# Setup phase reworked: the k_stack fill is split, the zero fill is delayed, and filler matmuls run on TensorE between the start steps

A Trainium2 kernel in raw Bass, reviewed for correctness before it was run.

## The reference

~~~python
import numpy as np
import jax
import jax.numpy as jnp
def _softmax(x, axis=-1):
    return jax.nn.softmax(x, axis=axis)
def _gelu(x):
    return jax.nn.gelu(x, approximate=True)
def _silu(x):
    return jax.nn.silu(x)
def _sigmoid(x):
    return jax.nn.sigmoid(x)
def _layernorm(x, axis=-1, eps=1e-05):
    m = jnp.mean(x, axis=axis, keepdims=True)
    v = jnp.var(x, axis=axis, keepdims=True)
    return (x - m) / jnp.sqrt(v + eps)
def _scatter_add(tgt, idx, src, axis=0):
    return tgt.at[idx].add(src)
def _segment_sum(src, seg, n):
    return jax.ops.segment_sum(src, seg, n)
kernel_name = 'mk_adaln_d1_jaxref_r4_70e246'
def setup_inputs(seed: int=0):
    np.random.seed(seed)
    _w = jnp.asarray
    def _L0_attn_setup():
        import jax, jax.numpy as jnp
        import numpy as np
        N_HEADS = 16
        D_MODEL = 256
        SEQ_LEN = 512
        BATCH = 4
        key = jax.random.key(seed)
        k1, k2, k3 = jax.random.split(key, 3)
        std = 1.0 / np.sqrt(D_MODEL)
        x = jax.random.normal(k1, (BATCH, SEQ_LEN, D_MODEL), dtype=jnp.float32)
        w_qkv = std * jax.random.normal(k2, (D_MODEL, 3 * D_MODEL), dtype=jnp.float32)
        w_o = std * jax.random.normal(k3, (D_MODEL, D_MODEL), dtype=jnp.float32)
        return {'x': x, 'w_qkv': w_qkv, 'w_o': w_o}
    _L0_attn_in = _L0_attn_setup()
    def _L0_ffn_setup():
        import jax, jax.numpy as jnp
        import numpy as np
        N_EXPERTS = 8
        TOP_K = 2
        D_MODEL = 256
        HIDDEN = 1024
        ROUTED_H = 256
        BATCH, SEQ = (2, 1024)
        key = jax.random.key(seed)
        ks = jax.random.split(key, 8)
        std = 0.02
        return {'x': jax.random.normal(ks[0], (BATCH, SEQ, D_MODEL), dtype=jnp.float32), 'w12': std * jax.random.normal(ks[1], (N_EXPERTS, 2 * ROUTED_H, D_MODEL), dtype=jnp.float32), 'w3': std * jax.random.normal(ks[2], (N_EXPERTS, D_MODEL, ROUTED_H), dtype=jnp.float32), 'shared_w1': std * jax.random.normal(ks[3], (HIDDEN, D_MODEL), dtype=jnp.float32), 'shared_w2': std * jax.random.normal(ks[4], (HIDDEN, D_MODEL), dtype=jnp.float32), 'shared_w3': std * jax.random.normal(ks[5], (D_MODEL, HIDDEN), dtype=jnp.float32), 'router_w': std * jax.random.normal(ks[6], (N_EXPERTS, D_MODEL), dtype=jnp.float32), 'expert_bias': jnp.zeros((N_EXPERTS,), dtype=jnp.float32)}
    _L0_ffn_in = _L0_ffn_setup()
    _L0_c = _w((lambda *s: np.random.randn(*s).astype(np.float32) * 0.05)(8, 256))
    _L0_wmod = _w((lambda *s: np.random.randn(*s).astype(np.float32) * 0.05)(256, 6 * 256) * 256 ** (-0.5))
    _d = {'L0_attn_x': _L0_attn_in['x'], 'L0_attn_w_qkv': _L0_attn_in['w_qkv'], 'L0_attn_w_o': _L0_attn_in['w_o'], 'L0_ffn_w12': _L0_ffn_in['w12'], 'L0_ffn_w3': _L0_ffn_in['w3'], 'L0_ffn_shared_w1': _L0_ffn_in['shared_w1'], 'L0_ffn_shared_w2': _L0_ffn_in['shared_w2'], 'L0_ffn_shared_w3': _L0_ffn_in['shared_w3'], 'L0_ffn_router_w': _L0_ffn_in['router_w'], 'L0_ffn_expert_bias': _L0_ffn_in['expert_bias'], 'L0_c': _L0_c, 'L0_wmod': _L0_wmod}
    _x0 = _d['L0_attn_x']
    _d['L0_attn_x'] = jax.random.normal(jax.random.fold_in(jax.random.key(seed), 1), (8, 1024, 256), dtype=_x0.dtype)
    del _x0
    return _d
def reference(L0_attn_x, L0_attn_w_qkv, L0_attn_w_o, L0_ffn_w12, L0_ffn_w3, L0_ffn_shared_w1, L0_ffn_shared_w2, L0_ffn_shared_w3, L0_ffn_router_w, L0_ffn_expert_bias, L0_c, L0_wmod):
    def _L0_attn_ref(x, w_qkv, w_o):
        import jax, jax.numpy as jnp
        import numpy as np
        N_HEADS = 16
        D_MODEL = 256
        SEQ_LEN = 512
        BATCH = 4
        *lead, seq_len, d_model = x.shape
        head_dim = d_model // N_HEADS
        qkv = x @ w_qkv
        qkv = qkv.reshape(*qkv.shape[:-1], N_HEADS, 3 * head_dim)
        qkv = jnp.einsum('...Thd->...hTd', qkv)
        q, k, v = jnp.split(qkv, 3, axis=-1)
        scores = jnp.einsum('...hqd,...hkd->...hqk', q, k) / np.sqrt(d_model).astype(x.dtype)
        causal = jnp.tri(seq_len, dtype=bool)
        scores = jnp.where(causal, scores, jnp.asarray(-1e+30, dtype=scores.dtype))
        attn = jax.nn.softmax(scores, axis=-1)
        out = jnp.einsum('...hqk,...hkd->...qhd', attn, v)
        out = out.reshape(*out.shape[:-2], d_model)
        return out @ w_o
    def _L0_ffn_ref(x, w12, w3, shared_w1, shared_w2, shared_w3, router_w, expert_bias):
        import jax, jax.numpy as jnp
        import numpy as np
        N_EXPERTS = 8
        TOP_K = 2
        D_MODEL = 256
        HIDDEN = 1024
        ROUTED_H = 256
        BATCH, SEQ = (2, 1024)
        b, s, d = x.shape
        xf = x.reshape(-1, d)
        shared = jax.nn.silu(xf @ shared_w1.T) * (xf @ shared_w2.T) @ shared_w3.T
        scores = jax.nn.sigmoid(xf @ router_w.T)
        _, top_idx = jax.lax.top_k(scores + expert_bias, TOP_K)
        mask = jax.nn.one_hot(top_idx, N_EXPERTS, dtype=xf.dtype).sum(axis=-2)
        gates = scores * mask
        h12 = jnp.einsum('td,ehd->teh', xf, w12)
        h1, h2 = jnp.split(h12, 2, axis=-1)
        h = jax.nn.silu(h1) * h2 * gates[:, :, None]
        routed = jnp.einsum('teh,edh->td', h, w3)
        return (shared + routed).reshape(b, s, d)
    x = L0_attn_x
    mod = (_silu(L0_c) @ L0_wmod).reshape(L0_c.shape[0], 6, 1, -1)
    sa, ca, ga, sb, cb, gb = (mod[:, 0], mod[:, 1], mod[:, 2], mod[:, 3], mod[:, 4], mod[:, 5])
    ga = (2 * (ga >= 0) - 1) * jnp.maximum(jnp.abs(ga), 0.25)
    gb = (2 * (gb >= 0) - 1) * jnp.maximum(jnp.abs(gb), 0.25)
    h = _layernorm(x, axis=-1) * (1 + ca) + sa
    x = x + ga * _L0_attn_ref(h, L0_attn_w_qkv, L0_attn_w_o)
    h = _layernorm(x, axis=-1) * (1 + cb) + sb
    x = x + gb * _L0_ffn_ref(h, L0_ffn_w12, L0_ffn_w3, L0_ffn_shared_w1, L0_ffn_shared_w2, L0_ffn_shared_w3, L0_ffn_router_w, L0_ffn_expert_bias)
    return x
_drawn_inputs = setup_inputs
def setup_inputs(seed=0):
    import zlib
    import numpy as np
    out = dict(_drawn_inputs(seed))
    spreads = {'L0_ffn_expert_bias': (0.0, 0.8)}
    factors = {'L0_ffn_w12': 8.0,
     'L0_ffn_w3': 8.0,
     'L0_ffn_shared_w1': 6.794,
     'L0_ffn_shared_w2': 6.728,
     'L0_ffn_shared_w3': 6.709,
     'L0_ffn_router_w': 8.0}
    for name, (base, spread) in spreads.items():
        noise = np.random.default_rng([zlib.crc32(name.encode()), seed]).standard_normal(out[name].shape)
        drawn = base * np.exp(spread * noise) if base else spread * noise
        out[name] = jnp.asarray(drawn.astype(out[name].dtype))
    for name, factor in factors.items():
        out[name] = (out[name] * factor).astype(out[name].dtype)
    return out
~~~

## The kernel before

This version passed the check below.

Parts that the change does not touch are left out, as marked.

~~~python
from contextlib import ExitStack
import concourse.bass as bass
from concourse import mybir
ALU = mybir.AluOpType
ACT = mybir.ActivationFunctionType
AX = mybir.AxisListType
F32 = mybir.dt.float32
U32 = mybir.dt.uint32
I32 = mybir.dt.int32
BF16 = mybir.dt.bfloat16
F16 = mybir.dt.float16
P = 128
B, T, D = 8, 1024, 256
NH, HD = 16, 16
NT, NF = T // P, D // P
GH = 4
NG = NH // GH
VW = HD + 1
NE, RH, SH = 8, 256, 1024
NS = SH // RH
EPS = 1e-5
SCALE = 1.0 / 16.0
NEG = -1e30
Q_PART = (0, 0, 1)
K_PART = (0, 1, 0)
KS = HD * len(Q_PART)
SHIFT = 2
QK_SCALE = 16.0
SHIFT_UNIT = 4096.0
ROW_HALF = 64
PAIRS = GH // 2
QC = 256
NQ = T // QC
UNIT = [(g, c, kt) for g in range(NG) for c in range(NQ) for kt in range(2 * c + 2)]
SLOTS = len(UNIT)
GROUP = SLOTS // NG
STEPS = NG * NQ
STEP_END = [max(t for t, (g, c, _) in enumerate(UNIT) if g * NQ + c == n) for n in range(STEPS)]
DIAGS = 2 * STEPS
RING = 8
LAG = 4
SEG = {0: 0, 2: 1, 1: 2, 5: 3, 6: 4, 4: 5, 3: 6, 7: 7}
MAX_CHUNKS = (
# ... lines 44 to 53 left out
NCH = len(MAX_CHUNKS)
MASKED = [i for i, (pieces, _) in enumerate(MAX_CHUNKS) if any(k0 + nk == (qt + 1) * P for qt, k0, nk, _ in pieces)]
MAXES = PAIRS * NCH
TOPK = 2
ROWS = 256
RT = ROWS // P
ROUND = (B - 2, 2)
LIST = B * T + ROWS
IDLE = NE * LIST
LIST_ROWS = IDLE + ROWS
ALL_TILES = (B * T * TOPK + NE * (ROWS - 1)) // ROWS
FULL_TILES = -((NE * (ROWS - 1) - ROUND[0] * T * TOPK) // ROWS)
TILES = (FULL_TILES, ALL_TILES - FULL_TILES)
SIX_DONE = (ROUND[0] * T * TOPK + NE * (ROWS - 1)) // ROWS
SCORE_AT, ID_AT = 2 * D, 2 * D + 2 * NE
RW = ID_AT + 2
ORDER = [(r, i) for r in range(2) for i in range(TILES[r])]
W_SCALE = 64.0
W_PART, A_PART = (0, 1, 0), (0, 0, 1)
UW = NF * 2 * RH + 2 * D
UPS = 2 * NS * 2
DOWNS = NT
TAIL = (
# ... lines 77 to 83 left out
SPILL = (
    (4, "up", -2), (12, "up", -1), (15, "down", -4), (17, "down", -3), (18, "down", -2), (19, "down", -1), (27, "store", -1),
)
TAIL_OF_LAST = (
# ... lines 88 to 95 left out
HEAD = (
# ... lines 97 to 99 left out
ALWAYS = (
    (14, "qk", 2), (34, "qk", 3), (75, "load_x", 0), (70, "load_gates"),
)
EARLY = 2
FIRST_SENT = 4
# ... lines 105 to 115 left out
UNITS_OF_W = NS + NE
FIRST = (
# ... lines 118 to 123 left out
LAST = (
# ... lines 125 to 128 left out
SPILL_OF_LAST = (
    (4, "up", -2), (12, "up", -1), (15, "down", -4), (17, "down", -3), (18, "down", -2), (19, "down", -1), (27, "store", -1),
)
SECOND = (
# ... lines 133 to 141 left out
TABLES = {"first": (FIRST,), "second": (SECOND,), "loop": (SPILL, TAIL, HEAD, ALWAYS), "last": (SPILL_OF_LAST, TAIL_OF_LAST, LAST), "end": ()}
TABLES = {v: tuple(by_slot(x) for x in tables) for v, tables in TABLES.items()}
END_BEGIN = [
# ... lines 145 to 148 left out
END_TAIL = [
# ... lines 150 to 155 left out
END_FFN = []
# ... lines 157 to 159 left out
LATE_FFN = len(END_FFN) - 7
FFN_FROM = 52
LATE_LOW = 11
FFN_AT = [FFN_FROM + n * (ALL_TILES - FFN_FROM) // LATE_FFN for n in range(LATE_FFN)]
OUT_EARLY = 2 * ROUND[0]
OUT_AT = [SIX_DONE + 2 + m for m in range(OUT_EARLY)]
OUT_MADE = [at + 2 if at + 2 < ALL_TILES - 2 else ALL_TILES - 1 for at in OUT_AT[:-1]] + [ALL_TILES]
MAX_SLOTS = 14
NORMALISE_AT = 7
# ... lines 169 to 176 left out
PARTS_OF = {"up": 6, "down": 3}
# ... lines 178 to 257 left out
BODY = {"first": (True, False, False, True), "second": (True, True, False, True), "loop": (True, True, True, True),
        "last": (True, True, True, False), "end": (False, True, True, False)}
WORK = {v: work(v) for v in BODY}
WORK["start"] = [("turn", 0), ("turn", 1), ("qk", 0), ("qk", 1), ("v", 0), ("v", 1)]
WORK["start"] += [("max", 0, p) for p in range(MAXES)] + [("max_turn", 0)]
BUFFERS = 3
BUSY = {"scores": 4, "values": 8, "max": 5, "up": 6, "down": 13, "op": 46, "ot": 14, "ln": 18, "router": 9, "turn": 14,
        "qk": 46, "v": 46, "turn_out": 5, "max_turn": 8, "rank": 4, "count": 1, "mods": 60, "xr": 9, "tup": 28, "ty": 15}
READ = {"scores": 15, "max": 18, "up": 13, "down": 7, "op": 17, "ot": 15, "ln": 15, "router": 6, "turn": 17,
        "qk": 30, "v": 17, "max_turn": 14, "rank": 6, "count": 4, "mods": 16, "xr": 18, "tup": 18, "ty": 9}
READ_MASKED = 20
READER = {"op": "rest", "ln": "low", "rank": "place", "count": "lengths"}
RINGED = tuple(READ)
LAST_USES = {("scores", SLOTS - BUFFERS + i): i for i in range(BUFFERS)}
def use_of(step):
    return step[:3] if step[0] == "max" else step[:2]
def buffers(v, was):
    now, free, owner, took, after = 0, [0] * BUFFERS, list(was), {}, {}
    closed = set(was)
    for kind, *at in WORK[v]:
        for of, reader in READER.items():
            if reader == kind and (of, at[0]) in took:
                free[took[(of, at[0])]] = now + READ[of]
                closed.add((of, at[0]))
        use = use_of((kind, *at))
        if kind in RINGED and use not in took:
            open_ = [i for i in range(BUFFERS) if owner[i] in closed]
            i = min(open_, key=lambda i: (max(free[i], now), free[i], i))
            if use in LAST_USES:
                i = LAST_USES[use]
                assert i in open_, use
            now = max(now, free[i])
            took[use], after[use], owner[i] = i, (owner[i], owner[i] in took), use
        now += BUSY.get(kind, 0)
        if kind in RINGED and kind not in READER and (kind not in PARTS_OF or at[1] == PARTS_OF[kind] - 1):
            free[took[use]] = now + (READ_MASKED if kind == "max" and at[1] % NCH in MASKED else READ[kind])
            closed.add(use)
    return took, after, tuple(owner)
USES, AFTER, LEFT = {}, {}, {None: (None,) * BUFFERS}
BEFORE = {"start": None, "first": "start", "second": "first", "loop": "second", "last": "loop", "end": "last"}
for v in BEFORE:
    USES[v], AFTER[v], LEFT[v] = buffers(v, LEFT[BEFORE[v]])
assert LEFT["loop"] == LEFT["second"]
DVE_SETUP = 20
DVE_FIRST = 43
DVE_SECOND = 85
DVE_LOOP = 85
DVE_LAST = 104
POOL_SET = 15 + 2 * NE
def adaln_layer(nc, x, w_qk, w_v, w_o, ffn_w, router_w, bias, c_t, w_mod, out):
    gates_dram = nc.dram_tensor("gates", [B, 4 * D], F32).ap()
    gb_dram = nc.dram_tensor("gb", [1, B * D], F32).ap()
    sum_dram = [nc.dram_tensor(f"sum{p}", [B * T + ROWS, D], F32).ap() for p in range(2)]
    list_dram = nc.dram_tensor("lists", [LIST_ROWS, RW // 2], F32).ap()
    ffn_parts = nc.dram_tensor("ffn_parts", [NE, P, 2 * UW], F16).ap()
    x_v = x.rearrange("b (t p) d -> b p t d", p=P)
    base_v = sum_dram[0][0:B * T, :].rearrange("(b t p) d -> b p t d", b=B, p=P)
    sum_v = [x[0:B * T, :].rearrange("(b p t) d -> b p t d", b=B, p=P) for x in sum_dram]
    spare_v = [x[B * T:, :].rearrange("(t p) d -> p t d", p=P) for x in sum_dram]
    out_v = out.rearrange("b (p t) d -> b p t d", p=P)
    own_v = [x[(B - 1) * T:B * T, :].rearrange("(t p) d -> p t d", p=P) for x in sum_dram]
    own_out = out[B - 1].rearrange("(t p) d -> p t d", p=P)
    with ExitStack() as ctx:
        def sb(name, shape, dt):
            return ctx.enter_context(nc.sbuf_tensor(name, shape, dt))
        def psum(name, shape, dt):
            return ctx.enter_context(nc.psum_tensor(name, shape, dt))
        def sem(name):
            return ctx.enter_context(nc.semaphore(name))
        arena = sb("arena", [P, 2 * NG * PAIRS * T + RING * 2 * GH * QC], F16)
        parts = sb("parts", [P, 2, 2, T], F16)
        rows16 = sb("rows16", [P, NT, RW], F16)
# ... lines 330 to 339 left out
        o_raw = sb("o_raw", [P, 2, QC], F32)
        wqk_sb = sb("wqk_sb", [P, 2, NG, NF, P], F16)
        wv_sb = sb("wv_sb", [P, 2, NF, D], F16)
        wo_sb = sb("wo_sb", [P, NF, D], F32)
# ... lines 344 to 488 left out
        block = ctx.enter_context(nc.Block())
        def past(count):
            return not isinstance(count, int) or count > 0
        def at_unit(b, t):
# ... lines 493 to 513 left out
        ADDED = 16 * RT
        STACK = 16 * 4 * len(Q_PART)
        SHIFTED = 16 * 2
        PADS_OUT = 16 * (NE + 1)
        LISTED = 16 * TOPK * NT // 2
# ... lines 519 to 522 left out
        ZEROED = 16 * (B + 3)
        @block.sync
        def _(sp):
# ... lines 526 to 534 left out
            def stack(hb, g, many=2 * len(Q_PART)):
                sp.wait_ge(part_low, at_group(hb, g))
                for s in range(2):
                    for i in range(len(Q_PART))[:max(0, many - s * len(Q_PART))]:
                        to, of = slice(ROW_HALF * s + HD * i, ROW_HALF * s + HD * i + HD), HD * PAIRS * s
                        sp.dma_start(q_stack[to, g, :, :], parts[of:of + HD * PAIRS, g % 2, Q_PART[i], :]).then_inc(stacked[g], 16)
                        sp.dma_start(k_stack[to, g, :, :], parts[64 + of:64 + of + HD * PAIRS, g % 2, K_PART[i], :]).then_inc(stacked[g], 16)
            def shift(b, g):
                sp.wait_ge(rows_ready, at_group(b, g))
# ... lines 544 to 548 left out
            def fetch(e):
                g = ((e + 1) * 2 * UW - 1) // (2 * PAIRS * T)
                sp.wait_ge(exp_done, at_unit(B - 1, min(g, NG - 1) * GROUP + GROUP - 1))
                sp.wait_ge(expert_stored[e % 2], 16 * (e // 2 + 1))
                if g >= NG:
# ... lines 554 to 708 left out
        def _(pool):
# ... lines 710 to 724 left out
            gp.memset(max_part[:, :, :, :], NEG).then_inc(pool_set, 1)
            pool.wait_ge(pool_set, 11 + 2 * NE)
            gp.affine_select(tri[:, :], tri[:, :], [[1, P]], ALU.is_ge, 0.0, -1, -1).then_inc(pool_set, 1)
            gp.affine_select(ident[:, :], ident[:, :], [[-1, P]], ALU.not_equal, 1.0, 0, 1).then_inc(pool_set, 1)
            gp.affine_select(mask[:, 512 - P:], mask[:, 512 - P:], [[-1, P]], ALU.is_ge, NEG, 0, 1).then_inc(pool_set, 1)
            pool.wait_ge(pool_set, 14 + 2 * NE)
            gp.tensor_copy(ident_b[:, :], ident[:, :]).then_inc(pool_set, 1)
            def select(b, t):
                _, c, kt = UNIT[t]
                lo = P * (kt - 2 * c)
                pool.wait_ge(exp_done, at_unit(b, t))
                p = probs[:, t % RING, :].rearrange("p (j n) -> p j n", j=GH)[:, :, lo:lo + P]
                gp.affine_select(p, p, [[0, GH], [1, P]], ALU.is_ge, 0.0, 0, -1).then_inc(masked, 1)
            def inverse_std(to, of, minus_half, added, count, done):
                gp.tensor_scalar(of, of, EPS, None, ALU.add).then_inc(added, 1)
                pool.wait_ge(added, count)
                gp.tensor_tensor(to, of, minus_half, ALU.pow).then_inc(done, 1)
            def head_low(hb, v, i):
                pool.wait_ge(feat1_whole, at_half(hb, i))
                pool.wait_ge(feat1_ready, at_half(hb, i))
                gp.tensor_tensor(feat1_parts[:, 1, i, :], whole1(v, i), feat1_parts[:, 0, i, :], ALU.subtract).then_inc(feat1_low, 1)
            def norm1_inverse(hb):
                pool.wait_ge(var1_ready, at_half(hb, 1))
                inverse_std(rstd[:, 1, :], mean_var[:, :, 1], root[:, :], eps1_added, hb + 1, inv1_ready)
            def norm2_inverse(f, h):
                pool.wait_ge(var2_ready, at_half(f, h))
                t = slice(4 * h, 4 * h + 4)
                inverse_std(rstd[:, 0, t], mean_var[:, t, 1], root[:, t], eps2_added, at_half(f, h), inv2_ready)
            def row_halves(f, h):
                pool.wait_ge(row_high, at_half(f, h))
                t = slice(4 * h, 4 * h + 4)
                gp.tensor_tensor(rows16[:, t, D:2 * D], norm[:, t, :], rows16[:, t, 0:D], ALU.subtract).then_inc(row_low, 1)
            def row_rest(f, h):
                pool.wait_ge(chosen_ready, at_half(f, h))
                t = slice(4 * h, 4 * h + 4)
                gp.tensor_copy(row_scores[:, t, :], score[:, t, :]).then_inc(row_known, 1)
                gp.tensor_copy(row_ids[:, t, :], ids[:, bass.ds(f, 1), t].rearrange("p o t -> p t o")).then_inc(row_known, 1)
            def scatter(f, m):
                h = m // 4
                if m % 4 == 0:
                    pool.wait_ge(slots_ready, at_half(f, h))
                    pool.wait_ge(row_known, f * 4 + (2 * h + 2))
                    pool.wait_ge(row_low, at_half(f, h))
                for n in range(2 * m, 2 * m + 2):
                    gp.indirect_dma_start(list_dram, bass.IndirectOffsetOnAxis(ap=slot_now[:, n % TOPK, n // TOPK:n // TOPK + 1], axis=0),
                                          rows32[:, n // TOPK, :], None).then_inc(listed_done, 16)
            def make_pads():
                pool.wait_ge(listed_done, 2 * B * LISTED)
                gp.memset(pad_rows, 0.0).then_inc(pads_made, 1)
                pool.wait_ge(pads_made, 1)
                gp.tensor_copy(row_ids[:, 0:RT, :], pad_ids[:, :].unsqueeze(2)).then_inc(pads_made, 1)
            def add_tile(i):
                pool.wait_ge(part_done, 16 * 2 * B)
                pool.wait_ge(zeroed, ZEROED)
                pool.wait_ge(y_ready, at_tile(i))
                if i >= 2:
                    sums_of(pool, i - 2)
# ... lines 782 to 784 left out
            def low(f, k):
                pool.wait_ge(hidden_high, at_up(f, k))
                gp.tensor_tensor(hidden[:, 1, k % 8, :], silu_h[:, k % 2, :], hidden[:, 0, k % 8, :], ALU.subtract).then_inc(hidden_low, 1)
            def scale_x(f, h):
                pool.wait_ge(norm2_ready, at_half(f, h))
                x = x_sb[:, 4 * h:4 * h + 4, :]
                gp.tensor_tensor(x, x, gates[:, 1, :].unsqueeze(1).to_broadcast([P, 4, D]), ALU.mult).then_inc(x_scaled, 1)
            def move_v(b):
                pool.wait_ge(values_done, at_unit(b, -1))
                pool.wait_ge(v_ready, at_half(b, 1))
                to = v_sb[:, :, (NH - GH) * VW:NH * VW].rearrange("p t (h d) -> p t h d", d=VW)[:, :, :, 0:HD]
                gp.tensor_copy(to, v_last[:, :, :].rearrange("p t (h d) -> p t h d", d=HD)).then_inc(v_moved, 1)
# ... lines 797 to 801 left out
                        select(b, at[0])
                    elif kind == "normalise" and at[0] == 0:
                        if tail:
                            move_v(b)
                    elif kind == "var":
                        norm2_inverse(f, at[0])
                    elif kind == "norm1":
                        norm1_inverse(b + 1)
                    elif kind == "turn":
                        head_low(b + 1, v, at[0])
                    elif kind == "halves":
                        row_halves(f, at[0])
                    elif kind == "route":
                        row_rest(f, at[0])
                    elif kind == "pads":
                        make_pads()
                    elif kind == "ty":
                        add_tile(at[0])
                    elif kind == "scatter":
                        scatter(f, at[0])
                    elif kind == "hid" and (v != "end" or at[0] < LATE_LOW):
                        low(f, at[0])
                    elif kind == "ln":
                        scale_x(f, at[0])
            for _ in range(2):
                pool.sem_inc(hidden_low, 1)
            norm1_inverse(0)
            gp.memset(zeros, 0.0).then_inc(zeros_made, 1)
            batch(0, "first")
            batch(1, "second")
            for b in range(2, B - 1):
                batch(b, "loop")
            batch(B - 1, "last")
            batch(B, "end")
        @block.scalar
        def _(act):
            sc = nc.scalar
            act.wait_ge(c_in, 16)
            sc.activation(silu_c.rearrange("p f b -> p (f b)"), ct_sb, ACT.Silu).then_inc(c_ready, 1)
            act.wait_ge(pool_set, POOL_SET)
            def modulate(to, src, f, done):
                sc.activation(to, src, ACT.Identity, bias=mod_col[:, f:f + 1], scale=mod_col[:, 2 + f:3 + f]).then_inc(done, 1)
            def turn1(hb, v, i):
                if i == 0:
                    act.wait_ge(mod1_ready, hb + 1)
                    if v != "start":
                        act.wait_ge(qk_full, at_group(hb - 1, NG - 1))
                if v == "first" and i == 0:
                    act.wait_ge(mods_full, 1)
                elif v != "start" and i == 0:
                    act.wait_ge(op_full, at_half(hb - 2, 1))
                if v != "start" and i == 0:
                    act.wait_ge(feat1_low, at_half(hb - 1, 1))
                act.wait_ge(head_turned, at_half(hb, i))
                modulate(whole1(v, i), buffer_of(v, ("turn", i))[:, :], i, feat1_whole)
# ... lines 857 to 864 left out
            def shift_copy(b, v, g):
                act.wait_ge(max_turned, at_group(b, g))
                n = b * (NG * SHIFTED) + g * SHIFTED
                if past(n):
                    act.wait_ge(shift_in, n)
                sc.activation(shift_rows[:, :], buffer_b(v, ("max_turn", g))[0:SHIFT * GH, 0:T], ACT.Copy).then_inc(rows_ready, 1)
            def raw_copy(b, n):
                act.wait_ge(values_done, at_unit(b, end_of(n)))
# ... lines 873 to 987 left out
            for i in range(FIRST_SENT - len(Q_PART), len(Q_PART)):
                to, of = slice(ROW_HALF + HD * i, ROW_HALF + HD * i + HD), HD * PAIRS
                sc.dma_start(q_stack[to, 0, :, :], parts[of:of + HD * PAIRS, 0, Q_PART[i], :]).then_inc(stacked[0], 16)
                sc.dma_start(k_stack[to, 0, :, :], parts[64 + of:64 + of + HD * PAIRS, 0, K_PART[i], :]).then_inc(stacked[0], 16)
            part_hi(0, "start", 1)
            shift_copy(0, "start", 0)
# ... lines 994 to 1000 left out
        def _(dve):
            vec = nc.vector
            count = [0]
            def chain(ins, base):
                count[0] += 1
                ins.then_inc(dve_step, 1)
                dve.wait_ge(dve_step, base + count[0])
            def spread(base, x_of, t0, t1, done):
                for t in range(t0, t1):
                    vec.bn_stats(stats[:, t, :], x_of[:, t, :]).then_inc(dve_step, 1)
                    count[0] += 1
                dve.wait_ge(dve_step, base + count[0])
                for t in range(t0, t1):
                    ins = vec.bn_aggr(mean_var[:, t, :], stats[:, t, :])
# ... lines 1015 to 1021 left out
            def modulated(f, h, part, base):
# ... lines 1023 to 1025 left out
                for t in range(t0, t1):
                    vec.scalar_tensor_tensor(norm[:, t, :], x_sb[:, t, :], mean_var[:, t, 0:1], gates[:, 3, :],
                                             ALU.subtract, ALU.mult).then_inc(dve_step, 1)
                    count[0] += 1
                dve.wait_ge(dve_step, base + count[0])
                for t in range(t0, t1):
                    last = vec.scalar_tensor_tensor(norm[:, t, :], norm[:, t, :], rstd[:, 0, t:t + 1], gates[:, 2, :], ALU.mult, ALU.add)
# ... lines 1033 to 1051 left out
            def maxima(b, v, g, p):
# ... lines 1053 to 1056 left out
                if p % NCH not in MASKED:
                    vec.tensor_reduce(max_part[:, :, i, col:col + 1].rearrange("p s n -> p (s n)"), of, AX.X, ALU.max).then_inc(max_read, 1)
                    return
                for _, _, nk, at in pieces:
# ... lines 1061 to 1065 left out
            def shifts(b, g, base):
# ... lines 1067 to 1072 left out
                chain(vec.tensor_scalar(parts_of[0], max_row[:, :, :, :], -1.0 / SHIFT_UNIT, None, ALU.mult), base)
                vec.scalar_tensor_tensor(parts_of[1], max_row[:, :, :, :], -1.0 / SHIFT_UNIT, parts_of[0], ALU.mult, ALU.subtract).then_inc(max_ready, 1)
                dve.wait_ge(max_ready, at_group(b, g))
            def normalise(b, n, base):
# ... lines 1077 to 1125 left out
            def guards(v, base):
# ... lines 1127 to 1129 left out
                for m, idx in ((0, 0), (1, 3)):
                    g = mod_rest[:, idx * D:(idx + 1) * D]
                    chain(vec.tensor_scalar(guard[:, 0, m, :], g, 0.0, 2.0, ALU.is_ge, ALU.mult), base)
                    vec.scalar_tensor_tensor(guard[:, 1, m, :], g, -1.0, g, ALU.mult, ALU.max).then_inc(dve_step, 1)
                    count[0] += 1
                    chain(vec.tensor_scalar(guard[:, 0, m, :], guard[:, 0, m, :], -1.0, None, ALU.add), base)
# ... lines 1136 to 1172 left out
            def take_lengths(r, v, base):
                dve.wait_ge(count_full, r + 1)
                vec.tensor_copy(lengths[:, r, :], buffer_of(v, ("count", r))[:, 0:NE]).then_inc(count_read, 1)
                dve.wait_ge(count_read, r + 1)
                if r == 1:
# ... lines 1178 to 1273 left out
            def batch(b, v):
# ... lines 1275 to 1281 left out
                for kind, *at in WORK[v]:
# ... lines 1283 to 1332 left out
                    elif kind == "hid" and v == "end" and at[0] == UPS - 1:
                        last_low(f, at[0])
                    elif kind == "down" and at[1] == PARTS_OF["down"] - 1:
                        take_down(f, v, at[0])
                    elif kind == "spread1":
                        if at[0] == 0:
                            dve.wait_ge(x1_in, (b + 1) * 16 + 16)
                            dve.wait_ge(feat1_ready, at_half(b, 1))
                            mod_copy(b + 1, mod1_ready)
                        spread(base, rows, 4 * at[0], 4 * at[0] + 4, var1_ready)
                    elif kind == "norm1":
                        norm1(b + 1, base)
                    elif kind == "qk":
                        split(b if at[0] >= EARLY else b + 1, v, at[0])
                    elif kind == "share":
                        n = at[0]
                        dve.wait_ge(w_high, n + 1)
                        to = ffn_sb[:, n, :, :] if n < NS else expert_sb[n % 2]
                        vec.scalar_tensor_tensor(to[:, 1, :], stage[n % 2], W_SCALE, to[:, 0, :], ALU.mult, ALU.subtract).then_inc(w_low, 1)
                    elif kind == "v":
                        take_v(b + 1, v, at[0])
                assert v != "first" or count[0] == DVE_FIRST, count[0]
                assert v != "second" or count[0] == DVE_SECOND, count[0]
                assert v != "loop" or count[0] == DVE_LOOP, count[0]
                assert v != "last" or count[0] == DVE_LAST, count[0]
            dve.sem_inc(v_moved, 1)
            dve.sem_inc(part_done, 32)
            vec.memset(k_stack[:, :, :, :], SHIFT_UNIT).then_inc(dve_step, 1)
            count[0] += 1
            dve.wait_ge(x1_in, 16)
            for h in range(2):
                spread(0, rows, 4 * h, 4 * h + 4, var1_ready)
            dve.wait_ge(setup_full, 1)
            vec.tensor_copy(mod_sb, misc[0:B, :]).then_inc(setup_read, 1)
            norm1(0, 0)
            dve.wait_ge(setup_full, 2)
            mt = mod_t[:, :, :].rearrange("p b k -> p k b")
            ps = pv[:, 0:4 * B].rearrange("p (k b) -> p k b", k=4)
            vec.tensor_scalar(mt[:, 0:2, :], ps[:, 0:2, :], 0.0, None, ALU.add).then_inc(dve_step, 1)
            count[0] += 1
            vec.tensor_scalar(mt[:, 2:4, :], ps[:, 2:4, :], 1.0, None, ALU.add).then_inc(setup_read, 1)
            dve.wait_ge(setup_read, 2)
            dve.wait_ge(dve_step, count[0])
            mod_copy(0, mod1_ready)
            dve.wait_ge(qk_in, 16)
            for s in range(2):
                high, low = (wqk_sb[:, a, :, :, :].rearrange("p g f (q s m) -> p (g f q) s m", q=2, s=2)[:, :, s, :] for a in range(2))
                of = wqk_in.rearrange("p g f (q m s) -> p (g f q) m s", q=2, s=2)[:, :, :, s]
                chain(vec.tensor_scalar(high, of, W_SCALE, None, ALU.mult), 0)
                chain(vec.scalar_tensor_tensor(low, of, W_SCALE, high, ALU.mult, ALU.subtract), 0)
            for i in range(NF):
                dve.wait_ge(feat1_whole, at_half(0, i))
                dve.wait_ge(feat1_ready, at_half(0, i))
                vec.tensor_tensor(feat1_parts[:, 1, i, :], whole1("start", i), feat1_parts[:, 0, i, :], ALU.subtract).then_inc(feat1_low, 1)
            dve.wait_ge(weights_in, 16 * 4)
            chain(vec.tensor_scalar(wv_sb[:, 0, :, :], wv_in, W_SCALE, None, ALU.mult), 0)
            vec.scalar_tensor_tensor(wv_sb[:, 1, :, :], wv_in, W_SCALE, wv_sb[:, 0, :, :], ALU.mult, ALU.subtract).then_inc(wv_ready, 1)
            chain(vec.tensor_scalar(rw_sb[:, 0, :, :], rw_in, W_SCALE, None, ALU.mult), 0)
            chain(vec.scalar_tensor_tensor(rw_sb[:, 1, :, :], rw_in, W_SCALE, rw_sb[:, 0, :, :], ALU.mult, ALU.subtract), 0)
            dve.wait_ge(pool_set, POOL_SET)
            for g in range(EARLY):
                split(0, "start", g)
            for h in range(2):
                take_v(0, "start", h)
            for p in range(MAXES):
                maxima(0, "start", 0, p)
            shifts(0, 0, 0)
            assert count[0] == DVE_SETUP, count[0]
            batch(0, "first")
            batch(1, "second")
            for b in range(2, B - 1):
                batch(b, "loop")
            batch(B - 1, "last")
            batch(B, "end")
        @block.tensor
        def _(pe):
            mm = nc.tensor.matmul
            pe.wait_ge(c_ready, 1)
            pe.wait_ge(mod_in, 16)
            for f in range(NF):
                last = mm(misc[0:B, :], silu_c[:, f, :], wmod_sb[:, f, :], start=(f == 0), stop=(f == NF - 1))
            last.then_inc(setup_full, 1)
            pe.wait_ge(pool_set, POOL_SET)
            pe.wait_ge(setup_read, 1)
            for k in range(2 * NF):
                last = nc.tensor.transpose(pv[:, k * B:(k + 1) * B], mod_sb[:, k * P:(k + 1) * P], ident[0:B, 0:B])
            last.then_inc(setup_full, 1)
            def was_read(b, use):
                kind, *at = use
                if kind == "max_turn":
                    pe.wait_ge(rows_ready, at_group(b if at[0] else b + 1, at[0]))
                elif kind == "router":
                    pe.wait_ge(score_ready, at_half(b - 1, at[0]))
                elif kind == "rank":
                    pe.wait_ge(slots_ready, at_half(b - 1, at[0]))
                elif kind == "count":
                    pe.wait_ge(count_read, at[0] + 1)
                elif kind == "mods":
# ... lines 1431 to 1454 left out
                elif kind == "qk":
                    pe.wait_ge(part_low, at_group(b if at[0] >= EARLY else b + 1, at[0]))
                elif kind == "v":
                    pe.wait_ge(v_ready, at_half(b + 1, at[0]))
# ... lines 1459 to 1470 left out
            def qk(b, v, g):
                to = take(b, v, ("qk", g))
                pe.wait_ge(feat1_low, at_half(b if g >= EARLY else b + 1, 1))
                for c in range(2):
                    for x in range(len(W_PART)):
# ... lines 1476 to 1479 left out
            def make_v(b, v, h):
                if v == "start":
                    pe.wait_ge(wv_ready, 1)
                to = take(b, v, ("v", h))
                pe.wait_ge(feat1_low, at_half(b + 1, 1))
# ... lines 1485 to 1490 left out
            def max_rows(b, v, g, p):
# ... lines 1492 to 1501 left out
                last.then_inc(max_full, 1)
            def max_turn(b, v, g):
                of = b if v != "start" and g else b + 1
                take(b, v, ("max_turn", g))
# ... lines 1506 to 1511 left out
            def scores(b, v, t):
                g, c, kt = UNIT[t]
                lo = P * (kt == 2 * c + 1)
                if t % GROUP == 0:
                    pe.wait_ge(shift_in, b * (NG * SHIFTED) + (g + 1) * SHIFTED)
                to = take(b, v, ("scores", t))
                for i in range(PAIRS):
# ... lines 1519 to 1598 left out
            def batch(b, v):
                f = b - 1
                units, tail, spill, head = BODY[v]
                for kind, *at in WORK[v]:
# ... lines 1603 to 1645 left out
                    elif kind == "rank":
# ... lines 1647 to 1654 left out
                        mm(to[:, 0:4 * NE].rearrange("p (t e) -> p t e", t=4), ones[:, :], carry[:, :].unsqueeze(1).to_broadcast([P, 4, NE]),
                           start=False, stop=True).then_inc(rank_full, 1)
                    elif kind == "mods":
                        to = take(b, v, ("mods",))
                        pe.wait_ge(mod_rest_in, 16)
                        for c in range(2):
                            for i in range(NF):
                                last = mm(to[0:B, c * 512:(c + 1) * 512], silu_c[:, i, :], wmod_rest[:, i, c * 512:(c + 1) * 512],
                                          start=(i == 0), stop=(i == NF - 1))
                        last.then_inc(mods_full, 1)
                    elif kind == "count":
                        to = take(b, v, ("count", at[0]))
                        pe.wait_ge(carried, 2 * sum(ROUND[:at[0] + 1]))
                        mm(to[:, 0:NE], ones[:, :], carry[:, :], start=True, stop=True).then_inc(count_full, 1)
                    elif kind == "up":
                        k, i = at
# ... lines 1671 to 1678 left out
                        if i == 0:
                            to = take(b, v, ("down", k))
                            if v == "end" and k >= DOWNS // 2:
                                pe.wait_ge(hidden_low, at_up(f, LATE_LOW + 1))
                                pe.wait_ge(late_low, UPS - LATE_LOW)
                            else:
                                pe.wait_ge(hidden_low, at_up(f, 8 * (k // 4) + 9))
                        down(f, buffer_of(v, ("down", k)), k, i)
                    elif kind == "xr":
                        if at[0]:
                            know_expert(at[0] - 1)
                        take(b, v, ("xr", at[0]))
                        tile_turn(at[0], buffer_b(v, ("xr", at[0])))
                    elif kind == "tup":
                        if at[0] == 0:
                            pe.wait_ge(experts_in, 16 * NE)
                        if at[0] == ALL_TILES - 1:
                            know_expert(at[0])
                        tile_up(at[0], take(b, v, ("tup", at[0])))
                    elif kind == "ty":
                        tile_down(at[0], take(b, v, ("ty", at[0])))
                    elif kind == "turn":
                        turn1(b, v, at[0])
                    elif kind == "qk":
                        qk(b, v, at[0])
                    elif kind == "v":
                        make_v(b, v, at[0])
            for kind, *at in WORK["start"]:
                if (kind, *at) == ("qk", 0):
                    pe.wait_ge(setup_read, 2)
                if kind == "turn":
                    turn1(-1, "start", at[0])
                elif kind == "qk":
                    qk(-1, "start", at[0])
                elif kind == "v":
                    make_v(-1, "start", at[0])
                elif kind == "max":
                    max_rows(-1, "start", *at)
                else:
                    max_turn(-1, "start", at[0])
            pe.sem_inc(down_full, 1)
            batch(0, "first")
            batch(1, "second")
            for b in range(2, B - 1):
                batch(b, "loop")
            batch(B - 1, "last")
            batch(B, "end")
def kernel(**inputs):
    import numpy as np
    import concourse.bacc as bacc
    from concourse.bass_utils import run_bass_kernel_spmd
    a = {n[3:]: np.asarray(v) for n, v in inputs.items()}
    tight = np.ascontiguousarray
    qkv = a["attn_w_qkv"].reshape(NF, P, NG, GH, 3, HD)
    w_qk = tight(qkv[:, :, :, :, 0:2].transpose(1, 2, 0, 4, 5, 3)).reshape(P, NG, NF, P)
    w_v = tight(qkv[:, :, :, :, 2].transpose(1, 0, 2, 3, 4)).reshape(P, NF, D)
    w_o = tight(a["attn_w_o"].reshape(NF, P, D).transpose(1, 0, 2))
    def unit(w1, w2, w3):
        w_up = np.concatenate([w1, w2], 0).reshape(2 * RH, NF, P).transpose(2, 1, 0).reshape(P, -1)
        w_down = w3.reshape(D, 2, P).transpose(2, 1, 0).reshape(P, -1)
        return np.concatenate([w_up, w_down], 1)
    units = [unit(a["ffn_shared_w1"][h:h + RH], a["ffn_shared_w2"][h:h + RH], a["ffn_shared_w3"][:, h:h + RH]) for h in range(0, SH, RH)]
    units += [unit(a["ffn_w12"][e, :RH], a["ffn_w12"][e, RH:], a["ffn_w3"][e]) for e in range(NE)]
    arrays = {
        "x": tight(a["attn_x"]),
        "w_qk": w_qk, "w_v": w_v, "w_o": w_o,
        "ffn_w": tight(np.stack(units)),
        "router_w": tight(a["ffn_router_w"].reshape(NE, NF, P).transpose(2, 1, 0)),
# ... lines 1747 to 1751 left out
    args = {n: nc.dram_tensor(n, v.shape, mybir.dt.from_np(v.dtype), kind="ExternalInput").ap() for n, v in arrays.items()}
    args["out"] = nc.dram_tensor("out", (B, T, D), F32, kind="ExternalOutput").ap()
# ... lines 1754 to 1757 left out
~~~

## The change

The change shortens setup and keeps the PE clock from falling back while TensorE waits for its first operands. Only the first `EARLY` groups of `k_stack` are filled at the head of the Vector queue. The other groups are filled after the weight splits, and the zero buffer waits until the value weights are split. Between the start steps TensorE issues throwaway matmuls into the idle `pv` bank, with the identity as stationary operand and constant `k_stack` columns as moving operand.

~~~diff
--- before.py
+++ after.py
@@ -297,9 +297,9 @@
 BEFORE = {"start": None, "first": "start", "second": "first", "loop": "second", "last": "loop", "end": "last"}
 for v in BEFORE:
     USES[v], AFTER[v], LEFT[v] = buffers(v, LEFT[BEFORE[v]])
 assert LEFT["loop"] == LEFT["second"]
-DVE_SETUP = 20
+DVE_SETUP = 23
 DVE_FIRST = 43
 DVE_SECOND = 85
 DVE_LOOP = 85
 DVE_LAST = 104
@@ -825,8 +825,9 @@
                         scale_x(f, at[0])
             for _ in range(2):
                 pool.sem_inc(hidden_low, 1)
             norm1_inverse(0)
+            pool.wait_ge(wv_ready, 1)
             gp.memset(zeros, 0.0).then_inc(zeros_made, 1)
             batch(0, "first")
             batch(1, "second")
             for b in range(2, B - 1):
@@ -1356,10 +1357,11 @@
                 assert v != "loop" or count[0] == DVE_LOOP, count[0]
                 assert v != "last" or count[0] == DVE_LAST, count[0]
             dve.sem_inc(v_moved, 1)
             dve.sem_inc(part_done, 32)
-            vec.memset(k_stack[:, :, :, :], SHIFT_UNIT).then_inc(dve_step, 1)
-            count[0] += 1
+            for g in range(EARLY):
+                vec.memset(k_stack[:, g, :, :], SHIFT_UNIT).then_inc(dve_step, 1)
+                count[0] += 1
             dve.wait_ge(x1_in, 16)
             for h in range(2):
                 spread(0, rows, 4 * h, 4 * h + 4, var1_ready)
             dve.wait_ge(setup_full, 1)
@@ -1388,8 +1390,12 @@
             chain(vec.tensor_scalar(wv_sb[:, 0, :, :], wv_in, W_SCALE, None, ALU.mult), 0)
             vec.scalar_tensor_tensor(wv_sb[:, 1, :, :], wv_in, W_SCALE, wv_sb[:, 0, :, :], ALU.mult, ALU.subtract).then_inc(wv_ready, 1)
             chain(vec.tensor_scalar(rw_sb[:, 0, :, :], rw_in, W_SCALE, None, ALU.mult), 0)
             chain(vec.scalar_tensor_tensor(rw_sb[:, 1, :, :], rw_in, W_SCALE, rw_sb[:, 0, :, :], ALU.mult, ALU.subtract), 0)
+            for g in range(EARLY, NG):
+                vec.memset(k_stack[:, g, :, :], SHIFT_UNIT).then_inc(dve_step, 1)
+                count[0] += 1
+            dve.wait_ge(dve_step, count[0])
             dve.wait_ge(pool_set, POOL_SET)
             for g in range(EARLY):
                 split(0, "start", g)
             for h in range(2):
@@ -1702,11 +1708,21 @@
                     elif kind == "qk":
                         qk(b, v, at[0])
                     elif kind == "v":
                         make_v(b, v, at[0])
+            def keep_clock(n):
+                for _ in range(n):
+                    mm(pv[:, :], ident_b[:, :], k_stack[:, NG - 1, 0, 0:512], start=True, stop=True)
             for kind, *at in WORK["start"]:
                 if (kind, *at) == ("qk", 0):
                     pe.wait_ge(setup_read, 2)
+                    keep_clock(8)
+                elif kind == "max" and at[1] == 0:
+                    keep_clock(4)
+                elif kind == "max":
+                    keep_clock(1)
+                elif kind == "max_turn":
+                    keep_clock(8)
                 if kind == "turn":
                     turn1(-1, "start", at[0])
                 elif kind == "qk":
                     qk(-1, "start", at[0])
@@ -1715,8 +1731,9 @@
                 elif kind == "max":
                     max_rows(-1, "start", *at)
                 else:
                     max_turn(-1, "start", at[0])
+            keep_clock(6)
             pe.sem_inc(down_full, 1)
             batch(0, "first")
             batch(1, "second")
             for b in range(2, B - 1):
~~~

## The check

The check is the build for the chip, then a run in the instruction-level simulator with its race detector on. The run must end, and the outputs must be finite and agree with the reference within bounds. The ways it can end:

A. it passes
B. a data race: two accesses to the same memory (SBUF, PSUM or DRAM) that nothing orders, a PSUM bank conflict among them
C. a semaphore race: a wait that different increments can meet, or an increment or clear that is not ordered with a wait and can change what the wait sees
D. deadlock or hang: instructions wait on each other for ever, whether the build finds the cycle, the simulator stops, or the run times out
E. NaN or inf turns up in an output or on the way
F. wrong values: finite, but they differ from the reference by more than the check allows
G. a read of memory that was never written or still holds another tile's data, or an access out of bounds
H. the build refuses the kernel: no space, an operand or instruction that the hardware rules do not allow, or a check of the builder such as low-precision accumulation
I. the chip stops the program with an error

## The review, before the run

**k_stack group 3, the operand of the filler matmuls (least trusted).** `keep_clock` reads `k_stack[:, NG - 1, 0, 0:512]`, which is group 3.
- Before the change, one memset covered all groups at the head of the DVE stream. `spread` then waited on `dve_step`, so `setup_read` at 2 implied that the fill was complete.
- The head loop is now `for g in range(EARLY)`, which fills groups 0 and 1 only. Group 3 is filled by `for g in range(EARLY, NG)`, after the `wqk_sb`, `feat1_parts`, `wv_sb` and `rw_sb` work.

The first filler call is `keep_clock(8)` before `("qk", 0)`. It follows the two `turn` steps and `pe.wait_ge(setup_read, 2)`.
- DVE raises `setup_read` to 2 before `mod_copy(0, mod1_ready)`. Its memset of group 3 comes later in the same stream.
- Nothing PE has waited for by then lies after that memset.
- In the other direction, DVE waits for `qk_in`, `feat1_whole`, `feat1_ready`, `weights_in` and its own `dve_step`. The two feat1 semaphores come through ACT from the turns, which precede the fillers in PE order. None tells DVE that the eight matmuls have finished reading.

The PE read and the DVE write of group 3 are therefore unordered both ways, which is a data race. In time the read should come first, so the operand is also unwritten and the simulator would supply NaN. That NaN lands in `pv`, which no visible code reads before a later values group starts there. It need not reach an output, although a NaN check on each instruction would stop earlier than the race report.

**Later fillers.** DVE runs `dve.wait_ge(dve_step, count[0])` after the late memsets and before `split`. With three buffers and six takes before the first max, `("v", 1)` probably reuses a qk buffer and waits on `part_low`. The calls of 4, 1, 8 and 6 then follow the fill. That wait does not help the first call.

**Stack DMA against filler reads.** `stack` for group 3 waits for `part_low` of that group. That needs `("qk", 3)`, which PE issues in `first`, after every filler. Safe.

**pv.** DVE's two setup reads end with `.then_inc(setup_read, 1)`, and PE waits for 2. The first read has only a `dve_step` increment, but the engine finishes in order; `spread` and `modulated` appear to rely on the same thing by keeping only their last instruction. Each filler uses `start=True, stop=True`, writes at most one bank and leaves no open group. The first real values group comes later in PE order.

**ident_b.** It is written under `pool_set`, and PE waits for `POOL_SET` before its transposes. Safe. Its declaration is not shown, so its dtype beside the F16 operand is a small build risk.

**Counts.** The head memset goes from one increment to two and the late loop adds two: 20 + 1 + 2 = 23, matching `DVE_SETUP`. The per-batch bases follow from it. `wv_ready` gains a second waiter but no new increment.

**Pool wait.** `pool.wait_ge(wv_ready, 1)` follows `norm1_inverse(0)`, so DVE's `norm1` is not starved. `wv_ready` needs `weights_in` and the turned features, neither of which visibly depends on `zeros_made`. A cycle would need sync to wait for zeros before loading the weights; those lines are not shown.

**Real k_stack data.** Groups 0 and 1 are filled before their splits, and groups 2 and 3 before any `part_low`. No fill can overwrite stacked keys. Numerics of the real path are unchanged.

The Trainium skill's "TensorE: Matmul & The Clock Gate" supports the purpose, since the PE clock drops after an idle window. The fillers still need an operand ordered by semaphore. Group 0 would have been ordered at the first call.

A 0.06, B 0.52, C 0.02, D 0.03, E 0.17, F 0.01, G 0.16, H 0.02, I 0.01

Forecast: B

## The result

The version read memory that it had not written, or went out of bounds.

~~~text
RuntimeError: Attempt to read data for sbuf tensor arena (id: 6) accessed memory that's uninitialized
~~~

## The repair

A later version passed the same check. Against the failing version:

~~~diff
--- before.py
+++ after.py
@@ -1705,19 +1705,19 @@
                         tile_down(at[0], take(b, v, ("ty", at[0])))
                     elif kind == "turn":
                         turn1(b, v, at[0])
                     elif kind == "qk":
                         qk(b, v, at[0])
                     elif kind == "v":
                         make_v(b, v, at[0])
             def keep_clock(n):
                 for _ in range(n):
-                    mm(pv[:, :], ident_b[:, :], k_stack[:, NG - 1, 0, 0:512], start=True, stop=True)
+                    mm(pv[:, :], tri[:, :], mask[:, :], start=True, stop=True)
             for kind, *at in WORK["start"]:
                 if (kind, *at) == ("qk", 0):
                     pe.wait_ge(setup_read, 2)
                     keep_clock(8)
                 elif kind == "max" and at[1] == 0:
                     keep_clock(4)
                 elif kind == "max":
                     keep_clock(1)
                 elif kind == "max_turn":
~~~

## Why

The fault is the moving operand of the filler matmuls: `mm(pv[:, :], ident_b[:, :], k_stack[:, NG - 1, 0, 0:512], start=True, stop=True)`. With `NG = 4` it reads group 3 of `k_stack`.

Before the change, `vec.memset(k_stack[:, :, :, :], SHIFT_UNIT)` filled all four groups at the head of the Vector queue. The change splits that fill. `for g in range(EARLY)`, with `EARLY = 2`, leaves groups 0 and 1 at the head. `for g in range(EARLY, NG)` fills groups 2 and 3 after the splits of `wqk_sb`, `feat1_parts`, `wv_sb` and `rw_sb`.

The order of events on the two engines is as follows.

- TensorE issues the two `turn` steps, passes `pe.wait_ge(setup_read, 2)` before `("qk", 0)`, and runs `keep_clock(8)`.
- The Vector engine raises `setup_read` to 2 at the `mt[:, 2:4, :]` write, before `mod_copy(0, mod1_ready)`.
- From there to the memset of group 3 the Vector queue still has four chained `wqk_sb` operations, two `feat1_parts` subtractions and the `wv_sb` and `rw_sb` splits. It also has waits on `qk_in`, `feat1_whole`, `feat1_ready` and `weights_in`.
- Nothing that TensorE has waited for lies after the late memset, so nothing holds the first eight fillers back until group 3 is written.

The simulator refuses such a read: "Attempt to read data for sbuf tensor arena (id: 6) accessed memory that's uninitialized". The message names `arena`, not `k_stack`. The arena is `2 * NG * PAIRS * T` elements plus a part sized by `RING`, which fits two stacks of `NG` groups and the probability ring. That `k_stack` is a view of it is an inference from those sizes.

The repair changes one line: the filler becomes `mm(pv[:, :], tri[:, :], mask[:, :], start=True, stop=True)`. Replacing the `k_stack` operand by `mask` is what removes the fault. Both `tri` and `mask` get their last shown writes from the Pool engine, and `pool.wait_ge(pool_set, 14 + 2 * NE)` waits for those writes. TensorE has passed `pe.wait_ge(pool_set, POOL_SET)`, with `POOL_SET = 15 + 2 * NE`, before any filler.

This is a cure, because the operand is now written and ordered by a semaphore. It removes the unordered pair of filler read and late memset as well, since the fillers no longer touch `k_stack`.

The rest of the change stays in the version that passes: the split memset, `DVE_SETUP = 23`, the delayed zero fill and the number of fillers. They are not faults in themselves. The split creates the fault only together with the filler's choice of operand.

The change from `ident_b` to `tri` is not needed for this message, since `ident_b` was also complete at `POOL_SET`. Whether it serves to match the dtype of `mask` is not settled. The message names no instruction, so the first filler is identified by code order. Whether the race detector would also have reported the unordered pair had the run gone on is not settled either; not run.

## On a chip

Probably little harm on a chip: the fillers would multiply whatever bytes lie in group 3 and put the product in `pv`, and the filler reads cannot change the stacked keys. By the Trainium skill's "PSUM — Partial Sum Buffer", a later matmul that opens its group with the first-matmul flag overwrites that product where it writes, so the harm would need a read of `pv` at places that no such group has overwritten. This rests on that page and on the code; no chip run is shown.

## The review in hindsight

The review named the cause exactly, the filler's read of group 3 against the late memset, but forecast B where the result is G. The step that went wrong is the end of "In time the read should come first, so the operand is also unwritten and the simulator would supply NaN." The read does come first and the operand is unwritten, but the simulator refused the read instead of supplying NaN. The review let the read go through and gave the race report the most weight, though it noted that a NaN check would stop earlier.

Its own order of events already favoured G. The memset stands behind several splits and two input waits, so it had not run when the first filler executed. A read that surely precedes the first write is first of all a read of unwritten memory, and a matmul operand is read in full.

The remark "Group 0 would have been ordered at the first call" says nothing of the later calls. Once group 0 is split, the stack DMAs write it, and no wait of TensorE on a `stacked` semaphore is shown before `keep_clock(4)`. As a full repair it would probably have opened a new unordered pair; not run.

## What to carry to other kernels

When a fill is split or moved later in a queue, list every reader of the moved part, filler instructions among them, and check that the waits of each cover the completion of the fill at its new place. A matmul operand whose value does not matter must still be written before it is read; the simulator stops at the read, whoever uses the result. If the write stands well behind the read in time as well as unordered with it, expect the unwritten read to be reported first. For dummy work, look first at constants that an already passed semaphore covers, as the repair does with `tri` and `mask`, and check that nothing writes them later.
